# A change to a kernel

A Trainium2 kernel in raw Bass. Each change is traced through the code before it is run; then its result is given, and at the end why.

## The kernel

This version passes the check below. Parts that the changes do not touch are left out, as marked.

~~~python
from contextlib import ExitStack
import numpy as np
import concourse.bass as bass
from concourse import mybir
F32 = mybir.dt.float32
F32R = mybir.dt.float32r
BF16 = mybir.dt.bfloat16
U32 = mybir.dt.uint32
U8 = mybir.dt.uint8
ALU = mybir.AluOpType
ACT = mybir.ActivationFunctionType
AX = mybir.AxisListType
ABSMAX = bass.bass_isa.ReduceOp.absmax
SUM = bass.bass_isa.ReduceOp.add
SIZE = {F32: 4, F32R: 4, BF16: 2, U8: 1}
P = 128
BATCH, SEQ, D = 4, 512, 512
NT = BATCH * SEQ // P
TPB = SEQ // P
KD = D // P
EPS = 1e-5
DI, DS, NH, HD = 1024, 128, 16, 64
# ... lines 23 to 32 left out
QKV = AKV * AGS
SCALE = float(D) ** -0.5
ASCALE = float(AHD) ** -0.5
HID = 1408
KH = HID // P
ABS, QUARTERS = 8, 4
MAGIC = 1.5 * 2.0 ** 23
# ... lines 40 to 42 left out
        self.engine, self.sig, self.seen = engine, sig, {}
    def wait_ge(self, name, count):
        if self.seen.get(name, 0) < count:
            self.engine.wait_ge(self.sig(name), count)
            self.seen[name] = count
class Steps:
    def __init__(self):
        self.n = 0
    def next(self):
        self.n += 1
        return self.n
# ... lines 54 to 64 left out
        long, after = self.held[key[0]]
# ... lines 66 to 70 left out
class Region:
    def __init__(self, nc, start, end):
        self.nc, self.at, self.end = nc, start, end
    def room(self, shape, dt):
        size = SIZE[dt]
        for extent in shape[1:]:
            size *= extent
        return -(-size // 32) * 32
    def one(self, name, shape, dt=F32):
        at, self.at = self.at, self.at + self.room(shape, dt)
        assert self.at <= self.end, (name, self.at, self.end)
        return self.nc.alloc_sbuf_tensor_at(name, list(shape), dt, offset=at)
    def ring(self, name, count, shape, dt=F32):
        return [self.one(f"{name}_{n}", shape, dt) for n in range(count)]
def decoder_kernel(nc, x_in, ctx_in, ctxT_in, mask_in, win_in, wout_in, d_in, dtb_in, alog_in, bw_in, cw_in,
                   lnw_in, lnb_in, wr_in, br_in, w1_in, b1_in, w2_in, b2_in, wqkv_in, wproj_in,
                   f1_in, f2_in, f3_in, out):
    with ExitStack() as top:
        signals = {}
        def sig(name):
            if name not in signals:
                signals[name] = top.enter_context(nc.semaphore(name))
            return signals[name]
# ... lines 94 to 100 left out
        top_end = nc.sbuf_usable_end // 32 * 32
# ... lines 102 to 164 left out
        in_win = (win_end - rt.at) // (KD * SEQ * SIZE[F32])
        wq = rt.one("wq", [P, BATCH, KD, SEQ])
        bscale = rt.one("bscale", [P, BATCH, 4, KD * KD])
        first_absd = Region(nc, rt.at, top_end).one("first_absd", [P, KD * HID // ABS])
        f1 = rt.one("f1", [P, KD, HID], BF16)
        first_stage = Region(nc, rt.at, top_end).one("first_stage", [P, KD * HID])
        f3, f2 = rt.one("f3", [P, KD, HID], BF16), rt.one("f2", [P, KH, D], BF16)
        fs, abs_sum = rt.one("fs", [P, 12]), rt.one("abs_sum", [P, 8])
        chunks_start = top_end - 2 * WCHUNKS * D * SIZE[F32]
        chunk_place = Region(nc, chunks_start, top_end)
        wchunk = [chunk_place.ring(f"wchunk{m}", WCHUNKS, [P, D]) for m in range(2)]
        qtmp_start = chunks_start - 2 * SEQ * SIZE[F32]
        qtmp = Region(nc, qtmp_start, chunks_start).one("qtmp", [P, 2 * SEQ])
        identb_start = qtmp_start - P * SIZE[BF16]
        identb = Region(nc, identb_start, qtmp_start).one("identb", [P, P], BF16)
        ph = Region(nc, rt.at, identb_start)
        ctx = ph.ring("ctx", 2, [P, TPB, D])
        mk = ph.ring("mk", 2, [P, SEQ], U8)
        hide = ph.ring("hide", 2, [P, SEQ])
        wr, br = ph.one("wr", [P, D]), ph.one("br", [P, 1])
        before = ph.one("before", [P, P])
# ... lines 186 to 190 left out
        b_u, b_uT = ph.ring("b_u", 2, [P, D]), ph.ring("b_uT", 2, [P, D])
        sc = ph.ring("sc", 3, [P, SEQ])
        pT = ph.ring("pT", 2, [P, SEQ])
        sm = ph.ring("sm", 3, [P, 6])
# ... lines 195 to 200 stand in the diff
        c_h = ph.ring("c_h", 2, [P, BATCH * SLOTS])
        hT_hi, hT_lo = (ph.ring(n, 2, [P, BATCH * SLOTS], F32R) for n in ("hT_hi", "hT_lo"))
        stage = ph.one("stage", [P, KD * HID])
        wqkv_start = ph.at
        wqkv = ph.one("wqkv", [P, KD, QKV])
        wqkv_end = ph.at
        absd = ph.one("absd", [P, KD * HID // ABS])
        stages = [first_stage, stage, stage]
        blk_place = Region(nc, blk_start, wqkv_start)
        blk = blk_place.ring("blk", BATCH, [P, D])
        blk_end = blk_place.at
# ... lines 212 to 219 stand in the diff
            for k in range(number):
                part = next(p for p in parts if p.end - p.at >= Region.room(p, shape, dt) or p is parts[-1])
                made.append(part.one(f"{name}_{k}", shape, dt))
# ... lines 223 to 229 stand in the diff
        at = spread("at", 1, [P, 3, BATCH * AH])[0]
# ... lines 231 to 245 stand in the diff
        def grouped(ap):
            return ap.rearrange("p (g r d) -> p g r d", g=AKV, r=R)
# ... lines 248 to 271 left out
        def tensor_program(e):
# ... lines 273 to 458 left out
            for i in range(NT + 2):
# ... lines 460 to 467 left out
                b, step = divmod(i - 7, TPB)
# ... lines 469 to 475 left out
            def ffn_up(f):
# ... lines 477 to 481 left out
                for k in range(KD):
                    cols = slice(k * P, (k + 1) * P)
# ... lines 484 to 510 left out
            def qkv_product(n):
                w.wait_ge("uT_lo", NT + n + 1)
                w.wait_ge("wqkv_lo", 2)
                for h in range(2):
                    bank = banks.claim(w, ("qkv", n, h), "qkv_ready", 2 * n + h + 1)
                    cols = slice(h * QKV // 2, (h + 1) * QKV // 2)
# ... lines 517 to 542 left out
            def turn_bf16(key, src, n, ready, let_go, turned):
                for part, a in enumerate(range(0, n, 8)):
# ... lines 545 to 547 left out
                    half = bank[:].bitcast(BF16)
# ... lines 549 to 596 left out
        def vector_program(e):
            w, own = Waits(e, sig), Steps()
            def a_stats(g):
                b, first, end = groups[g]
# ... lines 601 to 678 left out
            def scale_off(m, n):
# ... lines 680 to 682 left out
                half = NH // 2
# ... lines 684 to 690 left out
            def gate_y(m, n):
                cols = slice(n * 512, (n + 1) * 512)
# ... lines 693 to 697 left out
                part = y[m % 2][:, cols]
# ... lines 699 to 702 left out
            def gate_z(i, n):
                part = zs[i % 2][:, n * 512:(n + 1) * 512]
# ... lines 705 to 716 left out
            def add_state(m):
# ... lines 718 to 721 left out
                for n in range(2):
                    bank, part = banks.of["state", m, n], state[:, n * 512:(n + 1) * 512]
# ... lines 724 to 731 left out
            def low_yT(k, n):
                cols = slice(n * 512, (n + 1) * 512)
# ... lines 734 to 811 left out
            def to_fp8(val, tmp, done, n):
# ... lines 813 to 820 left out
                e.tensor_tensor(val, val, tmp, ALU.add).then_inc(sig("vector_step"), 1)
                w.wait_ge("vector_step", own.next())
                e.tensor_tensor(val, val, tmp, ALU.subtract).then_inc(sig(done), 1)
            def moments(i, st, mv, done):
                e.bn_stats(st[:], x[i][:]).then_inc(sig("vector_step"), 1)
                w.wait_ge("vector_step", own.next())
# ... lines 827 to 845 left out
            def invert_sum(i):
# ... lines 847 to 849 left out
                e.tensor_tensor(s[:, 4:5], s[:, 3:4], s[:, 2:3], ALU.add).then_inc(sig("sm_step"), 1)
                w.wait_ge("sm_step", 2 * i + 1)
                e.reciprocal(s[:, 5:6], s[:, 4:5]).then_inc(sig("sm_step"), 1)
            def add_recalled(i):
                w.wait_ge("sm_step", 2 * i + 2)
                w.wait_ge("recalled", i + 1)
                e.scalar_tensor_tensor(out=x[i][:], in0=banks.of["read", i][:], scalar=sm[i % 3][:, 5:6], in1=x[i][:],
                                       op0=ALU.mult, op1=ALU.add).then_inc(sig("x_recalled"), 1)
# ... lines 858 to 860 left out
            def weigh(i):
# ... lines 862 to 869 left out
                w.wait_ge("vector_step", own.next())
# ... lines 871 to 873 left out
            def weights_done(b):
                wc = route[b][:, 2, :]
                w.wait_ge("vector_step", dotted[TPB * b + TPB - 1])
                e.tensor_scalar(wc, wc, br[:], None, ALU.add).then_inc(sig("weighed"), 1)
            def select(b):
                wc, cnt, sel, acc = (route[b][:, n, :] for n in range(2, 6))
                w.wait_ge("route_kept", 3 * b + 1)
                w.wait_ge("weighed", b + 1)
                w.wait_ge("vector_step", dotted[-1])
                for c in range(TPB):
                    made = e.tensor_scalar(spare[:], wrow[:], wc[:, c:c + 1], None, ALU.is_ge, ALU.add,
                                           accum_out=cnt[:, c:c + 1])
                    if c < TPB - 1:
                        made.then_inc(sig("vector_step"), 1)
                        w.wait_ge("vector_step", own.next())
# ... lines 889 to 892 left out
                for c in range(1, TPB):
                    w.wait_ge("route_step", 10 * b + 1 + c)
                    e.tensor_tensor(acc[:, c:c + 1], acc[:, c - 1:c], sel[:, c - 1:c], ALU.add).then_inc(
                        sig("route_step"), 1)
            def pick_slots(b):
# ... lines 898 to 900 left out
                e.scalar_tensor_tensor(out=pos, in0=banks.of["pos", b][:, 0:TPB], scalar=1.0, in1=sel, op0=ALU.add,
                                       op1=ALU.mult).then_inc(sig("route_step"), 1)
                w.wait_ge("route_step", 10 * b + 6)
                e.tensor_scalar(pos, pos, -1.0, None, ALU.add).then_inc(sig("route_step"), 1)
# ... lines 905 to 911 left out
                e.tensor_scalar(acc, sel, -1.0, 1.0, ALU.mult, ALU.add).then_inc(sig("route_step"), 1)
# ... lines 913 to 918 left out
                e.tensor_scalar(rstd, rstd, 1.0, None, ALU.add).then_inc(sig("kept_ready"), 1)
            def low_gathered(b):
                slots = slice(b * SLOTS, (b + 1) * SLOTS)
                w.wait_ge("route_kept", 3 * b + 2)
                e.tensor_tensor(gathered_lo[:, :, slots], banks.of["rows", b][:].rearrange("p (k s) -> p k s", k=KD),
                                gathered_hi[:, :, slots].bitcast(F32), ALU.subtract).then_inc(sig("gathered_lo"), 1)
            def memory_limits(b):
                flat = wq[:, b].rearrange("p k n -> p (k n)")
                w.wait_ge(f"ctxT_loaded_{b}", 16)
                e.tensor_reduce(bscale[:, b, 0, :], flat.rearrange("p (g n) -> p g n", n=P), AX.X, ALU.max,
# ... lines 929 to 935 stand in the diff
                e.reciprocal(inv, safe).then_inc(sig("scale_step"), 1)
                w.wait_ge("scale_step", 3 * b + 2)
                e.tensor_scalar(inv, inv, FP8_MAX, None, ALU.mult).then_inc(sig("scale_step"), 1)
            def memory_fp8(b, n):
                part = wq[:, b].rearrange("p k n -> p (k n)")[:, n * 2 * SEQ:(n + 1) * 2 * SEQ]
                w.wait_ge("q_up", 2 * b + n + 1)
                to_fp8(part, qtmp[:], "fp8_done", 2 * b + n)
            w.wait_ge("x_mixed", NT)
            def low_half(m, f):
                w.wait_ge(f"half_hi_{m}", f + 1)
                e.tensor_tensor(half_lo[m][f % 2][:], wchunk[m][f % WCHUNKS][:], half_hi[m][f % 2][:].bitcast(F32),
                                ALU.subtract).then_inc(sig(f"half_lo_{m}"), 1)
# ... lines 948 to 953 stand in the diff
                if 3 <= i:
                    weigh_stats(i - 3)
                b, step = divmod(i - 5, TPB)
                if 0 <= b < BATCH:
                    if step == 0:
                        memory_limits(b)
                    elif step == 1:
                        memory_scales(b)
                    else:
                        memory_fp8(b, step - 2)
# ... lines 964 to 969 left out
                b, step = divmod(i - 6, TPB)
                if b >= 0:
                    if step == 0:
                        weights_done(b)
                    elif step == 1:
                        select(b)
                    elif step == 2:
                        pick_slots(b)
                    else:
                        low_gathered(b)
                if 1 <= i <= NT:
# ... lines 981 to 1013 stand in the diff
                                ALU.subtract).then_inc(sig("hT_lo"), 1)
            def low_qkv(n):
                cols = slice(n * KD // 2, (n + 1) * KD // 2)
                w.wait_ge("wqkv_hi", n + 1)
                e.tensor_tensor(wqkv_lo[:, cols, :], wqkv[:, cols, :], wqkv_hi[:, cols, :].bitcast(F32),
                                ALU.subtract).then_inc(sig("wqkv_lo"), 1)
            for f in range(KF):
                low_h(f)
                if f + 1 < KF:
                    low_half(1, f + 1)
                if f + 2 < KF:
# ... lines 1025 to 1044 stand in the diff
                w.wait_ge("x_kept", i + 1)
                w.wait_ge("scattered", n + 1)
                e.scalar_tensor_tensor(out=x[i][:], in0=banks.of["scatter", n][:], scalar=route[b][:, 2, c:c + 1],
                                       in1=x[i][:], op0=ALU.mult, op1=ALU.add).then_inc(sig("x_routed"), 1)
# ... lines 1049 to 1051 left out
            def d_normal(n):
# ... lines 1053 to 1055 left out
                normal_into(d_u[:], order[n], d_mv[0][n % 2]).then_inc(sig("u_ready"), 1)
            def low_du(n):
                w.wait_ge("uT_hi", 2 * NT + n + 1)
                e.tensor_tensor(d_uT_lo[:], banks.of["du", n][:], d_uT_hi[:].bitcast(F32), ALU.subtract).then_inc(
# ... lines 1060 to 1066 left out
            def attend_softmax(n):
# ... lines 1068 to 1075 left out
                e.tensor_reduce(raw, prod[:, 0:s + 1, :].rearrange("p t (h d) -> p (t h) d", d=AHD), AX.X,
                                ALU.add).then_inc(sig("at_step"), 1)
# ... lines 1078 to 1081 left out
                e.tensor_tensor(by_key(low), by_key(raw), top_.unsqueeze(1).broadcast_to([P, s + 1, AH]),
                                ALU.subtract).then_inc(sig("at_step"), 1)
            def attend_weights(n):
# ... lines 1085 to 1088 left out
                e.tensor_reduce(tot, expd.rearrange("p (t h) -> p h t", h=AH), AX.X, ALU.add).then_inc(
                    sig("at_step"), 1)
                w.wait_ge("at_step", 6 * n + 4)
                e.reciprocal(rec, tot).then_inc(sig("at_step"), 1)
# ... lines 1093 to 1095 left out
            def attend_add(n):
                s = n % BATCH
                for t in range(1, min(s, 2) + 1):
# ... lines 1099 to 1103 left out
                    e.tensor_tensor(o[n % 2][:], o[n % 2][:], pv[(PVS[n] + t - 1) % 2][:], ALU.add).then_inc(
                        sig("o_added"), 1)
            def add_to_x(n, key, done, ready):
                i = order[n]
                w.wait_ge(done, n + 1)
                e.tensor_tensor(x[i][:], x[i][:], banks.of[key, n][:], ALU.add).then_inc(sig(ready), 1)
            def e_stats(n):
                w.wait_ge("x_attended", n + 1)
                moments(order[n], d_st[1], d_mv[1][n % 2], "v_moments")
            def e_scales(n):
# ... lines 1114 to 1119 stand in the diff
                w.wait_ge("vector_step", own.next())
                if n:
# ... lines 1122 to 1124 left out
                w.wait_ge("vector_step", own.next())
                e.tensor_scalar(deq, lim, 1e-4, 1.0 / FP8_MAX, ALU.max, ALU.mult).then_inc(sig("vector_step"), 1)
                w.wait_ge("vector_step", own.next())
                e.reciprocal(inv, deq).then_inc(sig("e_scales"), 1)
            def e_fp8(n):
                w.wait_ge("eu_scaled", n + 1)
                to_fp8(eu[n % 2][:], et[:], "e_fp8", n)
# ... lines 1132 to 1134 left out
            def int8_scale(m, c):
                e.tensor_scalar(m[:, c + 2:c + 3], m[:, c:c + 1], EPS, 1.0 / 127.0, ALU.max, ALU.mult).then_inc(
                    sig("vector_step"), 1)
                w.wait_ge("vector_step", own.next())
                e.reciprocal(m[:, c + 1:c + 2], m[:, c + 2:c + 3]).then_inc(sig("vector_step"), 1)
                w.wait_ge("vector_step", own.next())
            def f_quantise(n):
# ... lines 1142 to 1145 left out
                normal_into(fu[:], order[n], d_mv[2][n % 2]).then_inc(sig("vector_step"), 1)
                w.wait_ge("vector_step", own.next())
                e.tensor_reduce(m[:, 0:1], fu[:], AX.X, ALU.max, apply_absolute_value=True).then_inc(
                    sig("vector_step"), 1)
                w.wait_ge("vector_step", own.next())
# ... lines 1151 to 1153 left out
                e.tensor_scalar(fu[:], fu[:], m[:, 1:2], MAGIC, ALU.mult, ALU.add).then_inc(sig("vector_step"), 1)
                w.wait_ge("vector_step", own.next())
# ... lines 1156 to 1159 left out
                e.tensor_scalar(fq[n % 2][:], fu[:], MAGIC, 127.0, ALU.subtract, ALU.min).then_inc(
# ... lines 1161 to 1167 left out
            def h_quantise(n):
# ... lines 1169 to 1172 left out
                w.wait_ge("vector_step", own.next())
                int8_scale(m, 5)
                e.tensor_tensor(m[:, 7:8], m[:, 7:8], fs[:, 9:10], ALU.mult)
                e.tensor_scalar(f_h[:], f_h[:], m[:, 6:7], MAGIC, ALU.mult, ALU.add).then_inc(sig("vector_step"), 1)
                w.wait_ge("vector_step", own.next())
                if n >= 2:
                    w.wait_ge("hq_turned", 2 * n - 2)
                e.tensor_scalar(hq[n % 2][:], f_h[:], MAGIC, 127.0, ALU.subtract, ALU.min).then_inc(
                    sig("hq_ready"), 1)
            def add_down(n):
                i = order[n]
                w.wait_ge("f_done", n + 1)
                e.scalar_tensor_tensor(out=x[i][:], in0=banks.of["down", n][:], scalar=fm[n % 3][:, 7:8], in1=x[i][:],
                                       op0=ALU.mult, op1=ALU.add).then_inc(sig("x_done"), 1)
# ... lines 1187 to 1190 left out
            for n in range(NT + 5):
# ... lines 1192 to 1217 left out
                    f_gate(h, 2)
                if a is not None:
# ... lines 1220 to 1225 stand in the diff
                    add_down(z)
                if n < 3:
                    for k in range(4 * n + 4, 4 * n + 8):
                        add_routed(k)
        def scalar_program(e):
# ... lines 1231 to 1240 left out
            def high_uT(i):
# ... lines 1242 to 1246 left out
                for k in range(KD):
                    for dst in (a_uT_hi[i % 2][:, k, :], un[:, k * P:(k + 1) * P]):
                        made = e.activation(dst, bank[:, k * P:(k + 1) * P], ACT.Identity, bias=lnb[:, k:k + 1],
# ... lines 1250 to 1376 left out
            def keep_row(b):
# ... lines 1378 to 1380 left out
                e.activation(wrow[:], banks.of["row", b][:], ACT.Copy).then_inc(sig("route_kept"), 1)
            def high_gathered(b):
                w.wait_ge("route_turn", 4 * b + 3)
                e.activation(gathered_hi[:, :, b * SLOTS:(b + 1) * SLOTS],
                             banks.of["rows", b][:].rearrange("p (k s) -> p k s", k=KD), ACT.Copy).then_inc(
                    sig("route_kept"), 1)
            def keep_place(b):
                w.wait_ge("route_turn", 4 * b + 4)
                e.activation(place[b][:], banks.of["place", b][:], ACT.Copy).then_inc(sig("route_kept"), 1)
# ... lines 1390 to 1396 left out
                    sig(f"half_hi_{m}"), 1)
            def sum_abs(n, part):
# ... lines 1399 to 1405 stand in the diff
                e.activation((absd if n else first_absd)[:], stages[n][:, cols], ACT.Abs,
                             accum_out=abs_sum[:, part:part + 1]).then_inc(sig("abs_summed"), 1)
            w.wait_ge("x_mixed", NT)
            for i in range(NT + 2):
# ... lines 1410 to 1417 left out
                b, step = divmod(i - 7, TPB)
                if b >= 0:
                    if step == 0:
                        keep_row(b)
                    elif step == 2:
                        high_gathered(b)
                    elif step == 3:
# ... lines 1425 to 1431 left out
            def gelu(f):
# ... lines 1433 to 1437 left out
                for dst in (c_h[f % 2], hT_hi[f % 2]):
                    made = e.activation(dst[:], banks.of["up", f][:], ACT.Gelu_apprx_tanh, bias=b1[:, f:f + 1])
# ... lines 1440 to 1446 left out
            w.wait_ge("route_kept", 3 * BATCH)
            for f in range(KF):
                gelu(f)
                if f + 1 < KF:
                    high_half(1, f + 1)
# ... lines 1452 to 1458 stand in the diff
            w.wait_ge("w_loaded", 16)
            w.wait_ge("up_done", KF)
            for n in range(2):
                cols = slice(n * KD // 2, (n + 1) * KD // 2)
                e.activation(wqkv_hi[:, cols, :], wqkv[:, cols, :], ACT.Copy).then_inc(sig("wqkv_hi"), 1)
# ... lines 1464 to 1480 left out
            def keep_oT(n):
                w.wait_ge("o_turned", n + 1)
                w.wait_ge("attended", n)
                e.activation(oT[:], banks.of["o", n][:], ACT.Copy).then_inc(sig("oT_ready"), 1)
            def keep_eT(n):
                w.wait_ge("eu_turned", n + 1)
                w.wait_ge("crossed", n)
                e.activation(eT[:], banks.of["eu", n][:], ACT.Copy).then_inc(sig("eT_ready"), 1)
            def keep_fqT(n):
                w.wait_ge("fq_turned", n + 1)
                w.wait_ge("h_done", 3 * n)
                e.activation(fqT[:], banks.of["fq", n, 0][:].bitcast(BF16)[:, 0:D], ACT.Copy).then_inc(
                    sig("fqT_ready"), 1)
            def keep_hqT(n):
                w.wait_ge("f_done", n)
                for part, (a, b) in enumerate(((0, 8 * P), (8 * P, HID))):
                    w.wait_ge("hq_turned", 2 * n + part + 1)
                    e.activation(hqT[:, a:b], banks.of["hq", n, part][:].bitcast(BF16)[:, 0:b - a],
                                 ACT.Copy).then_inc(sig("hqT_ready"), 1)
            def silu(n):
                for p, (a, b) in enumerate(parts):
                    w.wait_ge("g_done", 3 * n + p + 1)
                    w.wait_ge("h_ready", 3 * n)
# ... lines 1504 to 1510 stand in the diff
                    keep_oT(n - 2)
                if 0 <= n - 3 < NT:
# ... lines 1513 to 1526 left out
        def gpsimd_program(e):
# ... lines 1528 to 1533 left out
            def stats(g):
                b, first, end = groups[g]
                r1, r2, rr, gain, shift, tmp = (a_rs[b % 2][:, n, first:end] for n in range(6))
                mean, var = a_mv[b % 2][:, first:end, 0], a_mv[b % 2][:, first:end, 1]
                half, n = mhalf[:, 0:end - first], 10 * g
# ... lines 1539 to 1542 left out
                e.tensor_scalar(r1, var, EPS, 1.0, ALU.add, ALU.mult).then_inc(sig("stat_step"), 1)
                w.wait_ge("stat_step", n + 1)
                e.tensor_tensor(r1, r1, half, ALU.pow).then_inc(sig("stat_step"), 1)
# ... lines 1546 to 1550 left out
                e.tensor_scalar(r2, tmp, EPS, 1.0, ALU.add, ALU.mult).then_inc(sig("stat_step"), 1)
                w.wait_ge("stat_step", n + 5)
                e.tensor_tensor(r2, r2, half, ALU.pow).then_inc(sig("stat_step"), 1)
                w.wait_ge("stat_step", n + 6)
                e.tensor_tensor(rr, r1, r2, ALU.mult).then_inc(sig("stat_step"), 1)
                e.tensor_scalar(gain, r1, 1.0, 1.0, ALU.add, ALU.mult).then_inc(sig("stat_step"), 1)
# ... lines 1557 to 1559 left out
            def root_bc(i):
                s = sq[i % 2]
                w.wait_ge("bc_squared", i + 1)
                e.tensor_scalar(s[:, 0:2], s[:, 0:2], 1.0 / DS, EPS, ALU.mult, ALU.add).then_inc(sig("bc_rms"), 1)
                w.wait_ge("bc_rms", 2 * i + 1)
                e.tensor_tensor(s[:, 2:4], s[:, 0:2], mhalf[:, 0:2], ALU.pow).then_inc(sig("bc_rms"), 1)
            def decay_logs(i):
# ... lines 1567 to 1573 left out
                e.tensor_tensor(da, da, lg, ALU.subtract).then_inc(sig("dt_step"), 1)
# ... lines 1575 to 1580 left out
                e.tensor_tensor(low, da, dth[i % 2][:].bitcast(F32), ALU.subtract).then_inc(sig("dt_step"), 1)
# ... lines 1582 to 1601 left out
            def add_off(m, n):
# ... lines 1603 to 1605 left out
                cols = slice(n * 512, (n + 1) * 512)
                w.wait_ge("y_skip", m + 1)
                w.wait_ge("off_scaled", 2 * oi + n + 1)
                e.tensor_tensor(y[m % 2][:, cols], y[m % 2][:, cols], off[:], ALU.add).then_inc(sig("y_off"), 1)
# ... lines 1610 to 1647 left out
            def rstd(mv, moments, name, n):
                w.wait_ge(moments, n + 1)
                e.tensor_scalar(mv[:, 2:3], mv[:, 1:2], EPS, 1.0, ALU.add, ALU.mult).then_inc(sig(name), 1)
                w.wait_ge(name, 2 * n + 1)
                e.tensor_tensor(mv[:, 2:3], mv[:, 2:3], mhalf[:, 0:1], ALU.pow).then_inc(sig(name), 1)
            def hide_masked(b):
                w.wait_ge(f"mask_loaded_{b % 2}", 16 * (b // 2 + 1))
                if b >= 2:
                    w.wait_ge("masked", TPB * (b - 1))
# ... lines 1657 to 1663 stand in the diff
                return part.rearrange("p (g n) -> p g n", n=P), bscale[:, b, scale, n * 2 * KD:(n + 1) * 2 * KD] \
                    .unsqueeze(2).broadcast_to([P, 2 * KD, P])
# ... lines 1666 to 1669 left out
                e.tensor_tensor(view, view, scale, ALU.mult).then_inc(sig("q_up"), 1)
            def scale_down(b, n):
# ... lines 1672 to 1677 stand in the diff
                   allow_small_or_imprecise_dtypes=True).then_inc(sig("consts"), 1)
            diagonal(identb[:], 0.0, ALU.not_equal, -1, 1, 1.0, "consts", 11)
            for i in range(NT + 3):
                if i < NT:
                    rstd(b_mv[i % 2], "u_moments", "u_rstd", i)
                if 3 <= i:
                    rstd(c_mv[(i - 3) % 2], "v_moments", "v_rstd", i - 3)
# ... lines 1685 to 1691 stand in the diff
                elif b >= 0 and step == 2:
                    scale_up(b, 1)
                elif b >= 0 and step == 3:
# ... lines 1695 to 1705 stand in the diff
            ternary_total(1)
            ternary_total(2)
# ... lines 1708 to 1730 left out
            def attend_last(n):
                w.wait_ge("pv_ready", PVS[n] + 3)
                w.wait_ge("o_added", ADDS[n] + 2)
                e.tensor_tensor(o[n % 2][:], o[n % 2][:], pv[(PVS[n] + 2) % 2][:], ALU.add).then_inc(
                    sig("o_last"), 1)
            def scale_eu(n, row, ready, count, done):
                view = eu[n % 2][:].rearrange("p (g n) -> p g n", n=P)
                w.wait_ge(ready, count)
# ... lines 1739 to 1745 stand in the diff
                    rstd(d_mv[0][n % 2], "u_moments", "u_rstd", NT + n)
                if a is not None:
                    attend_odd(a)
# ... lines 1749 to 1762 left out
        def sync_program(e):
# ... lines 1764 to 1767 left out
            def load_piece(n):
                if rounds[n]:
                    w.wait_ge("win_lo", lands[:n].index(lands[n]) + 1)
# ... lines 1771 to 1785 left out
            def load_chunk(f):
                for m, src in enumerate((w1_in, w2_in)):
                    if f >= WCHUNKS:
# ... lines 1789 to 1803 stand in the diff
                e.dma_start(dst[:], src).then_inc(sig("ln_loaded"), 16)
            load_piece(1)
# ... lines 1806 to 1808 left out
            for dst, src in ((dtb, dtb_in), (nega, alog_in), (dvec, d_in)):
                e.dma_start(dst[:], src.broadcast_to([P, NH])).then_inc(sig("small_loaded"), 16)
            for dst, src in ((bw, bw_in), (cw, cw_in)):
                e.dma_start(dst[:], src).then_inc(sig("small_loaded"), 16)
# ... lines 1813 to 1819 left out
            e.dma_start(wr[:], wr_in.broadcast_to([P, D])).then_inc(sig("small_loaded"), 16)
            e.dma_start(br[:], br_in.broadcast_to([P, 1])).then_inc(sig("small_loaded"), 16)
            load_memory(1)
            e.dma_start(b1[:], b1_in).then_inc(sig("small_loaded"), 16)
# ... lines 1824 to 1842 stand in the diff
                w.wait_ge("x_done", n + 1)
                e.dma_start(out[order[n]], x[order[n]][:]).then_inc(sig("stored"), 16)
# ... lines 1845 to 1851 left out
def kernel(**inputs):
# ... lines 1853 to 1861 left out
    laid = {
        "x": g["x"].reshape(NT, P, D),
        "ctx": ctx.reshape(BATCH, TPB, P, D).transpose(0, 2, 1, 3),
# ... lines 1865 to 1897 left out
~~~

## The check

Each version is built for the chip and then run in the instruction-level simulator with its race detector on. The run must end, and the outputs must be finite and agree with the reference within bounds. A version can fail by a data race, a semaphore race, a deadlock, NaN or inf, wrong values, a read of memory that it has not written, or a refusal by the build. The simulator fills memory that was never written with NaN and refuses most reads of bytes that still belong to an earlier tile.

## Change 1, to the kernel above

~~~diff
--- before.py
+++ after.py
@@ -195,6 +195,7 @@
         u3 = ph.ring("u3", 2, [P, TPB, D])
         wrow, spare = ph.one("wrow", [P, SEQ]), ph.one("spare", [P, SEQ])
         pick = ph.one("pick", [P, TPB, SLOTS])
+        limit_sums, ternary_sums = (1, 2, 3, 5), (4, 6, 7)
         ph = Region(nc, rt.at, identb_start)
         blk_start = ph.at
         half_hi, half_lo = ([ph.ring(f"{n}{m}", 2, [P, D], F32R) for m in range(2)] for n in ("half_hi", "half_lo"))
@@ -212,8 +213,10 @@
         wqkv_hi = Region(nc, fixed.at, place_start).one("wqkv_hi", [P, KD, QKV], F32R)
         wqkv_lo = Region(nc, wqkv_start, wqkv_end).one("wqkv_lo", [P, KD, QKV], F32R)
         late = [Region(nc, place_start, place_end), Region(nc, blk_start, blk_end)]
+        half_start = wqkv_start - KD * HID * SIZE[F32] // 2
+        after_ternary = [Region(nc, half_start, wqkv_start)]
         work = [Region(nc, fixed.at + KD * QKV * SIZE[F32R], place_start), Region(nc, place_end, spare_end),
-                Region(nc, wqkv_end, identb_start), Region(nc, blk_end, wqkv_start), Region(nc, qtmp_start, top_end)]
+                Region(nc, wqkv_end, identb_start), Region(nc, blk_end, half_start), Region(nc, qtmp_start, top_end)]
         wproj = work[3].one("wproj", [P, KD, D])
         def spread(name, number, shape, dt=F32, parts=work):
             made = []
@@ -223,7 +226,8 @@
             return made
         d_st = spread("d_st", 3, [P, 6])
         d_mv = [spread(f"{n}_mv", 2, [P, 4]) for n in "def"]
-        d_u, eu, fu = spread("d_u", 1, [P, D])[0], spread("eu", 2, [P, D]), spread("fu", 1, [P, D])[0]
+        d_u = spread("d_u", 1, [P, D])[0]
+        eu, fu = spread("eu", 2, [P, D], parts=after_ternary), spread("fu", 1, [P, D], parts=after_ternary)[0]
         d_uT_hi, d_uT_lo = (spread(n, 1, [P, D], F32R)[0] for n in ("d_uT_hi", "d_uT_lo"))
         qkv = spread("qkv", 5, [P, QKV])
         prod = spread("prod", 1, [P, BATCH, D])[0]
@@ -231,15 +235,15 @@
         ax = spread("ax", 1, [P, 3, AH])[0]
         o = spread("o", 2, [P, D])
         pv = spread("pv", 2, [P, D])
-        oT, et = spread("oT", 1, [P, D])[0], spread("et", 1, [P, D])[0]
+        oT, et = spread("oT", 1, [P, D])[0], spread("et", 1, [P, D], parts=after_ternary)[0]
         am = spread("am", 1, [P, 3, KD])[0]
-        eT = spread("eT", 1, [P, D])[0]
+        eT = spread("eT", 1, [P, D], parts=after_ternary)[0]
         fm = spread("fm", 3, [P, 8])
         g = spread("g", 1, [P, HID], parts=late)[0]
         hqT = spread("hqT", 1, [P, HID], BF16, parts=late)[0]
         f_h = spread("f_h", 1, [P, HID], parts=late)[0]
         fq = spread("fq", 2, [P, D], BF16, parts=late)
-        fqT = spread("fqT", 1, [P, D], BF16)[0]
+        fqT = spread("fqT", 1, [P, D], BF16, parts=after_ternary)[0]
         hq = spread("hq", 2, [P, HID], BF16)
         order = [s * TPB + j for j in range(TPB) for s in range(BATCH)]
         parts = [(0, 512), (512, 1024), (1024, HID)]
@@ -929,7 +933,7 @@
                                 apply_absolute_value=True).then_inc(sig("sum_ready"), 1)
             def memory_scales(b):
                 _, safe, inv, deq = (bscale[:, b, n, :] for n in range(4))
-                w.wait_ge("sum_all", b + 1)
+                w.wait_ge("sum_all", limit_sums[b])
                 e.tensor_scalar(safe, safe, 1e-6, None, ALU.max).then_inc(sig("scale_step"), 1)
                 w.wait_ge("scale_step", 3 * b + 1)
                 e.tensor_scalar(deq, safe, 1.0 / FP8_MAX, None, ALU.mult)
@@ -948,6 +952,26 @@
             def ternary_sum(n):
                 w.wait_ge("abs_summed", ABS * (n + 1))
                 e.tensor_reduce(fs[:, 4 * n:4 * n + 1], abs_sum[:], AX.X, ALU.add).then_inc(sig("sum_ready"), 1)
+            def ternary_scale(n):
+                w.wait_ge("sum_all", ternary_sums[n])
+                e.tensor_scalar(fs[:, 4 * n + 1:4 * n + 2], fs[:, 4 * n + 3:4 * n + 4], 1.0 / (D * HID), EPS,
+                                ALU.mult, ALU.max).then_inc(sig("vector_step"), 1)
+                w.wait_ge("vector_step", own.next())
+                e.reciprocal(fs[:, 4 * n + 2:4 * n + 3], fs[:, 4 * n + 1:4 * n + 2]).then_inc(sig("vector_step"), 1)
+                w.wait_ge("vector_step", own.next())
+            def ternary_part(n, q):
+                cols = slice(q * KD * HID // QUARTERS, (q + 1) * KD * HID // QUARTERS)
+                part = stages[n][:, cols]
+                dst = (f1, f3, f2)[n][:].rearrange("p a b -> p (a b)")[:, cols]
+                w.wait_ge("vector_step", own.n)
+                e.tensor_scalar(part, part, fs[:, 4 * n + 2:4 * n + 3], 1.0, ALU.mult, ALU.min).then_inc(
+                    sig("vector_step"), 1)
+                w.wait_ge("vector_step", own.next())
+                e.tensor_scalar(part, part, -1.0, MAGIC, ALU.max, ALU.add).then_inc(sig("vector_step"), 1)
+                w.wait_ge("vector_step", own.next())
+                if n:
+                    w.wait_ge("ternary", QUARTERS)
+                e.tensor_scalar(dst, part, MAGIC, None, ALU.subtract).then_inc(sig("ternary"), 1)
             for i in range(NT + 3):
                 if i < NT:
                     moments(i, b_st[i % 2], b_mv[i % 2], "u_moments")
@@ -981,33 +1005,14 @@
                     invert_sum(i - 1)
                 if 2 <= i <= NT + 1:
                     add_recalled(i - 2)
-            ternary_sum(0)
+                if i == 13:
+                    ternary_sum(0)
             select(BATCH - 1)
             pick_slots(BATCH - 1)
             low_half(0, 0)
             low_half(1, 0)
             low_gathered(BATCH - 1)
             low_half(0, 1)
-            def ternary_scale(n):
-                w.wait_ge("sum_all", BATCH + n + 1)
-                e.tensor_scalar(fs[:, 4 * n + 1:4 * n + 2], fs[:, 4 * n + 3:4 * n + 4], 1.0 / (D * HID), EPS,
-                                ALU.mult, ALU.max).then_inc(sig("vector_step"), 1)
-                w.wait_ge("vector_step", own.next())
-                e.reciprocal(fs[:, 4 * n + 2:4 * n + 3], fs[:, 4 * n + 1:4 * n + 2]).then_inc(sig("vector_step"), 1)
-                w.wait_ge("vector_step", own.next())
-            def ternary_part(n, q):
-                cols = slice(q * KD * HID // QUARTERS, (q + 1) * KD * HID // QUARTERS)
-                part = stages[n][:, cols]
-                dst = (f1, f3, f2)[n][:].rearrange("p a b -> p (a b)")[:, cols]
-                w.wait_ge("vector_step", own.n)
-                e.tensor_scalar(part, part, fs[:, 4 * n + 2:4 * n + 3], 1.0, ALU.mult, ALU.min).then_inc(
-                    sig("vector_step"), 1)
-                w.wait_ge("vector_step", own.next())
-                e.tensor_scalar(part, part, -1.0, MAGIC, ALU.max, ALU.add).then_inc(sig("vector_step"), 1)
-                w.wait_ge("vector_step", own.next())
-                if n:
-                    w.wait_ge("ternary", QUARTERS)
-                e.tensor_scalar(dst, part, MAGIC, None, ALU.subtract).then_inc(sig("ternary"), 1)
             def low_h(f):
                 w.wait_ge("hT_hi", f + 1)
                 e.tensor_tensor(hT_lo[f % 2][:], c_h[f % 2][:], hT_hi[f % 2][:].bitcast(F32),
@@ -1025,20 +1030,19 @@
                     low_half(0, f + 2)
                 if f in (4, 5):
                     memory_fp8(BATCH - 1, f - 4)
-                if f in (5, 12):
-                    ternary_sum((5, 12).index(f) + 1)
-                if f in (0, 6, 13):
-                    ternary_scale((0, 6, 13).index(f))
-                for n, first in enumerate((0, 6, 13)):
+                if f in (5, 13):
+                    ternary_sum((5, 13).index(f) + 1)
+                if f in (0, 7, 14):
+                    ternary_scale((0, 7, 14).index(f))
+                for n, first in enumerate((0, 7, 14)):
                     if first <= f < first + QUARTERS:
                         ternary_part(n, f - first)
-            ternary_part(2, QUARTERS - 1)
-            low_qkv(0)
-            low_qkv(1)
             w.wait_ge("small_loaded", 144)
             w.wait_ge("down_done", KF)
             for b in range(BATCH):
                 e.tensor_tensor(blk[b][:], banks.of["acc", b][:], b2[:], ALU.add).then_inc(sig("blk_ready"), 1)
+            low_qkv(0)
+            low_qkv(1)
             def add_routed(n):
                 i = order[n]
                 b, c = divmod(i, TPB)
@@ -1114,6 +1118,7 @@
                 u = eu[n % 2]
                 lim, inv, deq = (am[:, k, :] for k in range(3))
                 w.wait_ge("v_rstd", 2 * (NT + n) + 2)
+                w.wait_ge("ternary", 3 * QUARTERS)
                 if n >= 2:
                     w.wait_ge("eu_turned", n - 1)
                 normal_into(u[:], order[n], d_mv[1][n % 2]).then_inc(sig("vector_step"), 1)
@@ -1220,6 +1225,8 @@
                     attend_add(a)
                 if n < NT:
                     low_du(n)
+                if n < 2:
+                    ternary_part(2, QUARTERS - 2 + n)
                 if h is not None:
                     h_quantise(h)
                 if z is not None:
@@ -1399,7 +1406,7 @@
                 cols = slice(part * KD * HID // ABS, (part + 1) * KD * HID // ABS)
                 w.wait_ge(f"stage_loaded_{part // (ABS // 2)}", 16 * (n + 1))
                 if n:
-                    w.wait_ge("sum_ready", BATCH + n)
+                    w.wait_ge("sum_ready", ternary_sums[n - 1])
                     w.wait_ge("abs_summed", ABS * n + part)
                 elif part:
                     w.wait_ge("abs_summed", part)
@@ -1452,7 +1459,7 @@
                 if f + 2 < KF:
                     high_half(0, f + 2)
                 keep_x(f)
-                for n, first in ((1, 2), (2, 9)):
+                for n, first in ((1, 2), (2, 10)):
                     for part in range(3 * (f - first), min(3 * (f - first) + 3, ABS)):
                         if part >= 0:
                             sum_abs(n, part)
@@ -1504,7 +1511,7 @@
                     e.activation(g[:, a:b], banks.of["g", n, p][:, 0:b - a], ACT.Silu,
                                  scale=fm[n % 3][:, 3:4]).then_inc(sig("g_ready"), 1)
             w.wait_ge("blk_ready", BATCH)
-            w.wait_ge("ternary", 3 * QUARTERS)
+            w.wait_ge("ternary", 3 * QUARTERS - 2)
             w.wait_ge("wq_ready", 2 * BATCH)
             for n in range(NT + 5):
                 if 0 <= n - 2 < NT:
@@ -1657,7 +1664,7 @@
                 e.tensor_scalar(hide[b % 2][:], mk[b % 2][:], -1.0, 1e30, ALU.add, ALU.mult).then_inc(
                     sig("hidden"), 1)
             def limits(b):
-                w.wait_ge("sum_ready", b + 1)
+                w.wait_ge("sum_ready", limit_sums[b])
                 e.partition_all_reduce(bscale[:, b, 1, :], bscale[:, b, 0, :], P, ABSMAX).then_inc(sig("sum_all"), 1)
             def by_block(b, n, scale):
                 part = wq[:, b].rearrange("p k n -> p (k n)")[:, n * 2 * SEQ:(n + 1) * 2 * SEQ]
@@ -1672,6 +1679,10 @@
                 view, scale = by_block(b, n, 3)
                 w.wait_ge("fp8_done", 2 * b + n + 1)
                 e.tensor_tensor(view, view, scale, ALU.mult).then_inc(sig("wq_ready"), 1)
+            def ternary_total(n):
+                w.wait_ge("sum_ready", ternary_sums[n])
+                e.partition_all_reduce(fs[:, 4 * n + 3:4 * n + 4], fs[:, 4 * n:4 * n + 1], P, SUM).then_inc(
+                    sig("sum_all"), 1)
             w.wait_ge("x_mixed", NT)
             diagonal(before[:], 1.0, ALU.is_gt, 1, -1, 0.0, "consts", 8)
             e.iota(count[:], [[1, SLOTS]], base=0, channel_multiplier=0,
@@ -1685,7 +1696,10 @@
                 if i < NT and i % TPB == 0:
                     hide_masked(i // TPB)
                 b, step = divmod(i - 5, TPB)
-                if b >= 0 and step == 0:
+                if i == 13:
+                    limits(b)
+                    ternary_total(0)
+                elif b >= 0 and step == 0:
                     limits(b)
                 elif b >= 0 and step == 1:
                     scale_up(b, 0)
@@ -1695,11 +1709,6 @@
                     scale_down(b, 0)
                 if b >= 1 and step == 0:
                     scale_down(b - 1, 1)
-            def ternary_total(n):
-                w.wait_ge("sum_ready", BATCH + n + 1)
-                e.partition_all_reduce(fs[:, 4 * n + 3:4 * n + 4], fs[:, 4 * n:4 * n + 1], P, SUM).then_inc(
-                    sig("sum_all"), 1)
-            ternary_total(0)
             scale_up(BATCH - 1, 1)
             scale_down(BATCH - 1, 0)
             scale_down(BATCH - 1, 1)
@@ -1739,7 +1748,7 @@
                 e.tensor_tensor(view, view, am[:, row, :].unsqueeze(2).broadcast_to([P, KD, P]), ALU.mult).then_inc(
                     sig(done), 1)
             w.wait_ge("blk_ready", BATCH)
-            w.wait_ge("ternary", 3 * QUARTERS)
+            w.wait_ge("ternary", 3 * QUARTERS - 2)
             for n in range(NT + 3):
                 a, c, f = (n - lag if 0 <= n - lag < NT else None for lag in (1, 2, 3))
                 if n < NT:
@@ -1789,15 +1798,14 @@
                         w.wait_ge(f"half_lo_{m}", f - WCHUNKS + 1)
                     e.dma_start(wchunk[m][f % WCHUNKS][:], src[:, f, :]).then_inc(
                         sig(f"wchunk_loaded_{f % WCHUNKS}"), 16)
-            def load_stage(n):
-                for half in range(2):
-                    cols = slice(half * KD * HID // 2, (half + 1) * KD * HID // 2)
-                    if n == 1:
-                        w.wait_ge("route_kept", 3 * BATCH)
-                    if n == 2:
-                        w.wait_ge("ternary", QUARTERS + (half + 1) * QUARTERS // 2)
-                    e.dma_start(stages[n][:, cols], (f1_in, f3_in, f2_in)[n][:, cols]).then_inc(
-                        sig(f"stage_loaded_{half}"), 16)
+            def load_stage(n, half):
+                cols = slice(half * KD * HID // 2, (half + 1) * KD * HID // 2)
+                if n == 1:
+                    w.wait_ge("route_kept", 3 * BATCH)
+                if n == 2:
+                    w.wait_ge("ternary", QUARTERS + (half + 1) * QUARTERS // 2)
+                e.dma_start(stages[n][:, cols], (f1_in, f3_in, f2_in)[n][:, cols]).then_inc(
+                    sig(f"stage_loaded_{half}"), 16)
             e.dma_start(x[0][:], x_in[0]).then_inc(sig("x_first"), 16)
             load_piece(0)
             for dst, src in ((lnw, lnw_in), (lnb, lnb_in)):
@@ -1824,19 +1832,21 @@
             e.dma_start(b2[:], b2_in.broadcast_to([P, D])).then_inc(sig("small_loaded"), 16)
             for f in range(WCHUNKS):
                 load_chunk(f)
-            load_stage(0)
+            load_stage(0, 0)
+            load_stage(0, 1)
             load_memory(2)
             load_memory(3)
             for f in range(WCHUNKS, KF):
                 load_chunk(f)
                 if f == 4:
-                    load_stage(1)
+                    load_stage(1, 0)
+                    load_stage(1, 1)
                 if f == 6:
                     e.dma_start(wqkv[:], wqkv_in).then_inc(sig("w_loaded"), 16)
-                if f == 13:
-                    load_stage(2)
+                if f in (12, 14):
+                    load_stage(2, f // 2 - 6)
             w.wait_ge("blk_ready", BATCH)
-            w.wait_ge("ternary", 3 * QUARTERS)
+            w.wait_ge("ternary", 3 * QUARTERS - 2)
             w.wait_ge("wq_ready", 2 * BATCH)
             e.dma_start(wproj[:], wproj_in).then_inc(sig("w_loaded"), 16)
             for n in range(NT):
~~~

### Trace

1. The hunks, in order.
   - New tuples `limit_sums = (1, 2, 3, 5)` and `ternary_sums = (4, 6, 7)`.
   - New region `after_ternary` over the upper half of `stage`; `work[3]` ends at `half_start`.
   - `eu`, `fu`, `et`, `eT`, `fqT` move into that region.
   - `memory_scales` waits `sum_all` by tuple. `ternary_scale` and `ternary_part` move up. `ternary_sum(0)` moves to i == 13.
   - Ternary steps shift to f = 5, 13 (sum) and 0, 7, 14 (scale, parts). `low_qkv` moves below the `blk` adds.
   - `e_scales` gains a wait on `ternary` 12. Quarters 2 and 3 of stage 2 go into the late loop at n = 0, 1.
   - `sum_abs` waits by tuple, its second start goes 9 to 10. Scalar, gpsimd and sync wait `ternary` 10 instead of 12.
   - gpsimd: `limits` by tuple, `ternary_total(0)` at i == 13. sync: `load_stage` by halves, stage 2 at f = 12 and 14.

2. Space in `after_ternary`. The region is 4*1408*4/2 = 11264 bytes. Tiles: `eu` 2*2048, `fu` 2048, `et` 2048, `eT` 2048, `fqT` 1024, which is 11264. The fit is exact and `self.at <= self.end` accepts equality. `stage` ends at `wqkv_start`, so the region is its upper half. The `work` total depends on sizes left out (`QKV`, `SLOTS`), but that pool gives up 11264 bytes and sheds 11264 bytes of tiles.

3. Counts on `sum_ready`. Vector calls `memory_limits` at i = 5, 9, 13, 17 and `ternary_sum(0)` at the end of 13, then sums at f = 5 and 13. The sequence is limits 1, 2, 3, ternary 4, limits 5, ternary 6, 7, equal to both tuples. On gpsimd, i = 13 gives divmod(8, 4) = (2, 0); the new branch runs `limits(2)` then `ternary_total(0)`, so `sum_all` goes 3, 4, then 5 at i = 17, then 6, 7. The tuples match there too.

4. Can the early `ternary_sum(0)` hang? It waits `abs_summed` 8, which scalar's `sum_abs(0, part)` gives. Those calls are in left-out lines. On gpsimd, the `rstd` calls of i = 13 precede `ternary_total(0)`, so that block does not starve vector's i = 13 of them. No printed line forms a cycle.

5. `abs_sum` reuse: `sum_abs(1, …)` waits `sum_ready` 4, after the read by `ternary_sum(0)`; stage 2 waits 6. Both are the reads that must precede. `absd` first gets written at scalar f = 2, after `w.wait_ge("route_kept", 3 * BATCH)` and `gelu(0..2)`; the deeper chain runs through tensor lines left out.

6. Does the stage 2 loading stall? Sync issues half 0 after chunk 12 on `ternary` 6 (vector f = 8), half 1 after chunk 14 on `ternary` 8 (vector f = 10). Scalar reads half 1 from part 4 at f = 11. Chunk 14 with even two slots needs `half_lo` 13, that is `low_half(1, 12)` at vector f = 11, whose `high_half(1, 12)` scalar issues before `sum_abs` in that same f. Nothing circles. `ternary_sum(2)` at f = 13 follows scalar parts 6, 7 at f = 12.

7. Quarters: KF is 16 (the old run f = 13, 14, 15 plus one call). Now f = 14, 15 do q0, q1, giving `ternary` 10; n = 0, 1 do q2, q3, giving 12. q0 and q1 are the lower half of `stage`, so `work` tiles there are free at 10. The upper half is first written by `e_scales(0)` after `w.wait_ge("ternary", 3 * QUARTERS)`. Would that wait block q3 behind itself? `attend_add` has lag 1 and comes late in the iteration (`a`), and scalar's `keep_oT(n - 2)` shows lag 2, so `x_attended` for 0 cannot exist before n = 2; q3 at n = 1 is ahead. `et` and `fu` follow on vector, `eT` and `fqT` through `eu_turned` and `fq_turned`. Whether tensor has its own wait on `ternary` is not printed.

8. The swap of `low_qkv` and the `blk` adds. Bytes first: `blk` covers the start of the half rings, after `w.wait_ge("down_done", KF)`; `wqkv_lo` covers `wqkv`, and no late tile lies in [wqkv_start, wqkv_end) or in `wqkv_hi`. No data conflict.

9. What did the old order give for free? Old: `blk_ready` came after `low_qkv`, which waits `wqkv_hi` 2, which scalar produces after `w.wait_ge("w_loaded", 16)`. Sync issues wproj after `w.wait_ge("blk_ready", BATCH)`, with `.then_inc(sig("w_loaded"), 16)`. Thus the first wait on `w_loaded` was always over before the second DMA could add to it.

10. Is there another line in the new order that does this? Sync's gates are `blk_ready` 4, `ternary` 10 and `wq_ready` 8. `blk_ready` needs `small_loaded` and `down_done` 16, which need scalar only up to `gelu(15)`. `ternary` 10 needs vector f = 15 and scalar's `sum_abs` at f = 12. `wq_ready` 8 needs vector's `memory_fp8` at f = 4, 5 and gpsimd. None needs scalar's statement `w.wait_ge("w_loaded", 16)`, which stands after the f loop, nor `wqkv_hi`. Sync itself never waits on `w_loaded` in the printed lines between the two issues.

11. Can the wait then be met wrongly? `wqkv` is issued at f = 6 and `wproj` at the end, both on sync, both adding 16 to one semaphore in steps from separate DMA engines. The Trainium skill's DMA page says two DMAs in flight on one semaphore let a wait pass before the first has fully landed, and that completion is not FIFO per issuing engine. If the two are in flight together, `wproj` increments can make up part of the 16 while some of `wqkv` is outstanding, and scalar would then copy unfinished bytes into `wqkv_hi`. In practice `wqkv` lands long before, so values would probably be right.

12. Other shared load semaphores: `stage_loaded_{half}` increments for stage 2 follow `ternary` 6 and 8, which imply earlier landings; `wchunk_loaded` is gated by `half_lo`. Those keep their order.

13. Weighing. Counts, space, quarters and region reuse close on printed lines. The unclosed point is in steps 9 to 11: moving `low_qkv` after `blk` removes the only printed chain between scalar's wait on `w_loaded` 16 and the `wproj` increments. If both DMAs can be in flight, the pair is unordered on every schedule, so the race detector should report it. Smaller risks are a hang from hidden `sum_abs(0)` or tensor waits. A semaphore race is expected.

Verdict before the run: it fails with a semaphore race (chance of passing: 20 in 100).

### Result

The version passed the check.

## Why change 1 passed

A near version failed with a data race:

~~~text
RaceCondition: Single-core race (core 0)
READ(bscale_144) without proper synchronization with prior op WRITE(bscale_144) which is DVE instruction #816, but this READ is only synchronized with DVE instructions through #815.
Prior Instruction I-7536 : DVE TensorReduce wait:S[ctxT_loaded_2]>=16 out=[dt.float32@bscale_144_set+128:[[256, 128], [1, 16]]] in=[dt.float32@wq_143_set+4096:[[8192, 128], [128, 16], [1, 128]]] op=AluOpType.max axis=AxisListType.X apply_absolute_value=True  update:S[sum_ready]++1
[cut]
~~~

From that version to this one (the hunks that bear on the fault; 14 others are left out):

~~~diff
--- before.py
+++ after.py
@@ -1003,10 +1006,6 @@
                 if 2 <= i <= NT + 1:
                     add_recalled(i - 2)
-                if i == 12:
+                if i == 13:
                     ternary_sum(0)
-                if i == 14:
-                    ternary_scale(0)
-                if 14 <= i < 14 + QUARTERS:
-                    ternary_part(0, i - 14)
             select(BATCH - 1)
             pick_slots(BATCH - 1)
~~~

The counts on `sum_ready` and `sum_all` are the easiest thing here to break. Both semaphores serve two users, and the tuples `limit_sums = (1, 2, 3, 5)`, `ternary_sums = (4, 6, 7)` hold only if Vector and Pool add in that order.

`if i == 13: ternary_sum(0)` stands after `memory_limits(2)` of the same trip, so the limits give 1, 2, 3, the ternary sum 4, the last limits 5. Pool matches with `limits(b)` and then `ternary_total(0)`.

The near version had `if i == 12:`. Its ternary sum was the third increment and `memory_limits(2)` the fourth. `limits(2)`, waiting for 3, could pass before the reduce with `wait:S[ctxT_loaded_2]>=16` wrote `bscale`. The message names that write, #816, with synchronisation only through #815. The reader is cut off; it is likely Pool's `partition_all_reduce`. The rule comes from code and message: a count proves only the increments up to it, in program order.

The upper half of `stage` is protected by `w.wait_ge("ternary", 3 * QUARTERS)` in `e_scales`.

The trace in hindsight. Step 3 had the deciding order right. The weighing in step 13 went wrong: "the race detector should report it" was assumed from a hazard on the Trainium skill's DMA page. The run reported nothing about `w_loaded`.

The observation in steps 9 and 10 stands on the printed lines: `low_qkv` now follows the `blk` adds and sync waits only for `ternary` 10, so nothing printed orders scalar's `w.wait_ge("w_loaded", 16)` before the `wproj` DMA. The kernel before the change had that chain, since `low_qkv` came before the `blk` adds and sync waited for `blk_ready`; whether the near version had it is not printed.

Why the checker accepts it is not shown. Both loads are issued by sync, `wqkv` at f = 6 and `wproj` after all chunks; by then `load_chunk(15)` has waited for `half_lo` 13, which needs the full count of chunk 12, issued on sync behind `wqkv`. The skill's DMA page says that an engine's increment lands only after every earlier write from that engine, so the full count of chunk 12, a load over 128 partitions, shows that `wqkv` has landed before `wproj` is issued.

To carry over. When several producers share one counted semaphore and one moves, list every increment in the engine's program order and match each wait to its ordinal. Two DMAs of one queue on one semaphore are not by themselves a forecast that the checker will object: look first whether the issuer, before the second, has waited for the first or for something that shows it landed.
